# Four state-space layers, then a routed mixture-of-experts feed-forward block

A Trainium2 kernel in raw Bass, and a series of changes to it. Each change is traced through the code, then its result is given.

The kernel runs NL * NB = 32 state-space steps as a software pipeline over PE, ACT, DVE, Pool and SP, then a feed-forward phase of one shared and eight routed experts over eight batches. For the second phase ACT copies RAW into WH, and DVE and Pool subtract to form WL[0] and WL[1], one 512-column slice per expert. The raw weights' space is then reused: the three hr tiles lie over RAW[0], and es, eb, ec and acc lie over slices 0 to 3 of RAW[1]. In body_ff PE forms the products, ACT and DVE evacuate and weigh them, and Pool sums them into acc. Counting semaphores, most of them one per kind of event, order all of this, and many orders hold only through chains such as wl_p, dn_mm and eo_a.

## The inputs

The reference program's inputs, by name, type and shape:

~~~text
L0_attn_x: float32 [8, 512, 128]
L0_attn_W_in: float32 [4, 128, 776]
L0_attn_conv_w: float32 [4, 512, 4]
L0_attn_conv_b: float32 [4, 512]
L0_attn_dt_bias: float32 [4, 8]
L0_attn_A_log: float32 [4, 8]
L0_attn_D: float32 [4, 8]
L0_attn_gate_norm_w: float32 [4, 256]
L0_attn_W_out: float32 [4, 256, 128]
L0_attn_block_norm_w: float32 [4, 128]
L0_attn_final_norm_w: float32 [128]
L0_ffn_norm_weight: float32 [128]
L0_ffn_router_w: float32 [8, 128]
L0_ffn_sw1: float32 [128, 512]
L0_ffn_sb1: float32 [512]
L0_ffn_sw2: float32 [512, 128]
L0_ffn_sb2: float32 [128]
L0_ffn_ew1: float32 [8, 128, 512]
L0_ffn_eb1: float32 [8, 512]
L0_ffn_ew2: float32 [8, 512, 128]
L0_ffn_eb2: float32 [8, 128]
L0_c: float32 [8, 128]
L0_wmod: float32 [128, 768]
~~~

## The kernel

This version passes the check below. Parts that the changes do not touch are left out, as marked.

~~~python
import concourse.bass as bass
from concourse import mybir
from contextlib import ExitStack
F32 = mybir.dt.float32
BF16 = mybir.dt.bfloat16
F32R = mybir.dt.float32r
ACT = mybir.ActivationFunctionType
ALU = mybir.AluOpType
AX = mybir.AxisListType
P = 128
NB, L, DM = 8, 512, 128
NL, DI, NH, HD, DS = 4, 256, 8, 32, 128
CH = 128
NC = L // CH
NE, HE = 8, 512
STEPS = NL * NB
EXPLN = "natural_log_exp_and_others"
C_WDT, C_BNW, C_CW, C_CB, C_DTB, C_NA, C_D, C_GW = 0, 32, 33, 49, 53, 54, 55, 57
NPAR = 60
NX = NE + 1
HT = HE // P
F_B1, F_B2, F_NW, F_FW, F_RW = 0, NX * HT, NX * HT + NX, NX * HT + NX + 1, NX * HT + NX + 2
NPAR2 = F_RW + NE
K_ID, K_MASK, K_SEL, K_SELX = 0, 128, 640, 1664
K_SELD, K_M1, K_M2, K_EPS5, K_EPS8, K_TRI = 1920, 1952, 1953, 1954, 1955, 1956
NCST = K_TRI + 64
W_COL = [DI, DI + P, 2 * DI, 2 * DI + DS, 0, P]
X0, X1, TB, TC = 0, 1, 2, 3
TURN_BANK = [4, 6, 7, 4]
def wait(eng, sem, value):
    if isinstance(value, int) and value <= 0:
        return
    eng.wait_ge(sem, value)
def build(nc, x, w_in, w_out, par, cst, c_t, wmod, par2, w1, w2, out):
    ctx = ExitStack()
    with ctx:
        scope = [ctx]
        def sb(name, cols, dt=F32, parts=P):
            return scope[0].enter_context(nc.sbuf_tensor(name, [parts, cols], dt))
        def sem(name):
            return ctx.enter_context(nc.semaphore(name))
        bank = [ctx.enter_context(nc.psum_tensor(f"bank{i}", [P, 512], F32)) for i in range(8)]
        h = sb("h", NB * L)
        xT = sb("xT", NB * L)
        PAR = sb("PAR", NL * NPAR)
        CST = sb("CST", NCST)
        MOD = sb("MOD", 48)
# ... lines 48 to 57 left out
        RAW = [sb(f"RAW{w}", NX * HE) for w in range(2)]
        scope[0] = ExitStack()
        WA = [sb(f"WA{t}", P) for t in range(6)]
        WDT = sb("WDT", 32)
# ... lines 62 to 76 left out
        E = [sb(f"E{g}", 512) for g in range(2)]
        M = [sb(f"M{i}", 512) for i in range(4)]
        S = [None] + [sb(f"S{c}", DI) for c in range(1, NC)]
# ... lines 80 to 93 left out
        WH = [sb(f"WH{w}", NX * HE, F32R) for w in range(2)]
        WL = [sb(f"WL{w}", NX * HE, F32R) for w in range(2)]
# ... lines 96 to 104 left out
        CT = sb("CT", L, BF16, parts=32)
# ... lines 106 to 124 left out
        s_ffw, s_out = sem("ffw_in"), sem("out_done")
        wh_a, wl_v, wl_p, c3_v = sem("wh_a"), sem("wl_v"), sem("wl_p"), sem("c3_v")
        pa, pv, pm_mm = sem("prep_a"), sem("prep_v"), sem("prep_mm")
        u_mm, r_a, hi_v, lo_v, dn_mm = sem("u_mm"), sem("r_a"), sem("hi_v"), sem("lo_v"), sem("dn_mm")
# ... lines 129 to 139 left out
        def blocks(eng, body):
            body(0, prep=True)
            body(1, prep=True)
            with eng.Fori(2, NB - 1) as b:
                body(b, prep=True)
            body(NB - 1, prep=False)
        block = ctx.enter_context(nc.Block())
        @block.sync
        def _(sp):
            def rows(src, at, n):
                return src[bass.ds(at, P * n)].rearrange("(p n) -> p n", n=n)
            def load_input(q):
                sp.dma_start(xin[:, q * 1024:(q + 1) * 1024].rearrange("p (n d) -> p n d", d=DM),
                             x[q * 1024:(q + 1) * 1024, :].rearrange("(n p) d -> p n d", p=P)).then_inc(s_x[q], 16)
# ... lines 154 to 162 left out
            sp.dma_start(PAR2[:, :], par2).then_inc(s_ffw, 16)
            for w, src in enumerate((w1, w2)):
                sp.dma_start(RAW[w][:, :], src).then_inc(s_ffw, 16)
            def body(k, A, B, C, N):
# ... lines 167 to 185 left out
            def store(b):
                first_row = sp.snap(b * L)
                sp.wait_ge(ob_a, b + 1)
                sp.dma_start(out[bass.ds(first_row, L), :].rearrange("(s p) d -> p s d", p=P),
                             ob.rearrange("p (s d) -> p s d", s=4)).then_inc(s_out, 16)
# ... lines 191 to 195 left out
        def _(pe):
# ... lines 197 to 203 left out
            def turn_input(b, odd):
                for half, free in enumerate((hup, xt_ev)):
                    wait(pe, xn_v, 3 * b + 2 + half)
                    wait(pe, free, b - 1)
# ... lines 208 to 216 left out
            def body(k, A, B, C, N):
# ... lines 218 to 226 left out
                def project(t):
                    wait(pe, wa[t], 16 * (k + 1))
                    wait(pe, tap_v[t - 2], 4 * (k + 1))
                    mm(bank[t % 2][:, :], WA[t][:, :], hn[:, :], start=True, stop=True).then_inc(pj_mm, 1)
# ... lines 231 to 238 left out
                def project_out():
                    wait(pe, wos_a, 2 * (i2 + 1))
                    if B:
                        wait(pe, t_ev, 4 * j + 3)
                    mm(bank[7][:, :], WO[:, 0:DM], y2[0][:, :], start=True, stop=False)
                    mm(bank[7][:, :], WO[:, DM:2 * DM], y2[1][:, :], start=False, stop=True).then_inc(out_mm, 1)
                def turn(c):
# ... lines 246 to 254 left out
                    else:
                        wait(pe, t_ev, 4 * j + 1)
                    for n, t in enumerate((X0, X1, TB)):
                        ins = nc.tensor.transpose(bank[TURN_BANK[c]][:, n * P:(n + 1) * P],
                                                  xbc[t][:, c * CH:(c + 1) * CH], ident)
# ... lines 260 to 366 left out
                    else:
                        wait(pe, zc_a, 2 * k + 2)
                    project_early(k + 1, 1)
            def project_early(n, t):
                wait(pe, wa[t], 16 * (n + 1))
                wait(pe, hn_v, n + 1)
                mm(bank[t][:, :], WA[t][:, :], hn[:, :], start=True, stop=True).then_inc(pj_mm, 1)
            pe.wait_ge(const_v, 2)
            pe.wait_ge(hup, NB)
            pe.wait_ge(sqh_a, 1)
            mm(bank[0][:, :], mean128[:, :], sqh[:, :], start=True, stop=True).then_inc(ms_mm, 1)
            pe.wait_ge(const_v, 9)
            pe.wait_ge(rb_a, 1)
            pe.wait_ge(xt_ev, NB)
            project_early(0, 0)
            project_early(0, 1)
            steps(pe, body)
            def square_mean(n):
                wait(pe, pa, 11 * n + 1)
                wait(pe, pv, 25 * n)
                mm(bank[7][:, :], mean128[:, :], sqf[:, :], start=True, stop=True).then_inc(pm_mm, 1)
            def mean(n):
                wait(pe, pv, 25 * n + 2)
                wait(pe, pa, 11 * n + 2)
                wait(pe, ob_a, n - 1)
                mm(bank[7][:, :], mean128[:, :], xT[:, bass.ds(n * L, L)], start=True, stop=True).then_inc(pm_mm, 1)
            def variance(n):
                wait(pe, pa, 11 * n + 4)
                mm(bank[7][:, :], mean128[:, :], sqf[:, :], start=True, stop=True).then_inc(pm_mm, 1)
            def square_mean_2(n):
                wait(pe, pa, 11 * n + 7)
                mm(bank[7][:, :], mean128[:, :], sqf[:, :], start=True, stop=True).then_inc(pm_mm, 1)
            def logits(n):
                wait(pe, pv, 25 * n + 6)
                for c in range(4):
                    ins = mm(bank[7][:, 8 * c:8 * c + 8], nT[:, c * P:(c + 1) * P], PAR2[:, F_RW:F_RW + NE],
                             start=True, stop=True)
                ins.then_inc(pm_mm, 1)
            def turn_weights(n):
                wait(pe, pv, 25 * n + 24)
                for c in range(4):
                    ins = nc.tensor.transpose(bank[7][:, :].bitcast(BF16)[0:32, c * P:(c + 1) * P],
                                              C3[:, 32 * c:32 * c + 32], idb[:, :])
                ins.then_inc(pm_mm, 1)
            NEXT = {7: square_mean, 13: mean, 18: variance, 26: square_mean_2, 31: logits}
            OWN = {4: turn_weights}
            def body_ff(b, prep):
                first = isinstance(b, int) and b == 0
                for e in range(NX):
                    q = b * NX + e
                    down = not (first and e == 0)
                    ep = (e - 1) % NX
                    for t in range(HT):
                        if e == 0 and t == 0:
                            wait(pe, pv, 25 * b + 7)
                            wait(pe, pa, 11 * b + 10)
                        if first and t == 0:
                            wait(pe, wl_v, e + 1)
                        if t < HT - 1:
                            wait(pe, r_a, 2 * (HT - 1) * (q - 1) + 2 * t + 2)
                        else:
                            wait(pe, lo_v, HT * q)
                        w = slice(e * HE + t * P, e * HE + (t + 1) * P)
                        nh = nH[:, bass.ds((b % 2) * L, L)]
                        nl = nL[:, bass.ds((b % 2) * L, L)]
                        mm(bank[t][:, :], WH[0][:, w], nh, start=True, stop=False)
                        mm(bank[t][:, :], WL[0][:, w], nh, start=False, stop=False)
                        mm(bank[t][:, :], WH[0][:, w], nl, start=False, stop=True).then_inc(u_mm, 1)
                        if down:
                            down_product(q - 1, ep, t, first)
                        if prep and HT * e + t in NEXT:
                            NEXT[HT * e + t](b + 1)
                        if HT * e + t in OWN:
                            OWN[HT * e + t](b)
                        if HT * e + t == 10 and not first:
                            if prep:
                                wait(pe, pa, 11 * b + 13)
                            else:
                                wait(pe, pv, 25 * b + 25)
                            turn_out(b - 1)
                    if down and ep > 0:
                        wait(pe, ec_v, b * NE - 1 if e == 0 else b * NE + ep - 1)
                        if ep == 1:
                            wait(pe, pv, 25 * b + 25)
                        mm(bank[6][:, :], selb[0:32, (ep - 1) * P:ep * P], CT[:, :],
                           start=True, stop=True).then_inc(cb_mm, 1)
            def down_product(q, e, t, first):
                if t == 0:
                    wait(pe, eo_a, q if e == 0 else q - 1)
                    if first:
                        wait(pe, wl_p, e + 1)
                if t < HT - 1:
                    wait(pe, r_a, 2 * (HT - 1) * q + 2 * t + 1)
                else:
                    wait(pe, hi_v, q + 1)
                w = slice(e * HE + t * P, e * HE + (t + 1) * P)
                dst = bank[4 + e % 2]
                mm(dst[:, :], WH[1][:, w], hH[t][:, :], start=(t == 0), stop=False)
                mm(dst[:, :], WL[1][:, w], hH[t][:, :], start=False, stop=False)
                wait(pe, lo_v, HT * q + t + 1)
                mm(dst[:, :], WH[1][:, w], hL[t][:, :], start=False, stop=(t == HT - 1)).then_inc(dn_mm, 1)
            def turn_out(b):
                wait(pe, fo_v, b + 1)
                for c in range(4):
                    ins = nc.tensor.transpose(bank[7][:, c * P:(c + 1) * P], fo[:, c * P:(c + 1) * P], ident)
                ins.then_inc(ft_mm, 1)
            pe.wait_ge(s_ffw, 48)
            pe.wait_ge(fin_v, 4 * STEPS)
            pe.wait_ge(o_v, STEPS)
            for e in range(NX):
                ins = mm(bank[7][:, e:e + 1], RAW[1][:, e * HE + (HT - 1) * P:(e + 1) * HE],
                         PAR2[:, F_B1 + HT * e + HT - 1:F_B1 + HT * e + HT], start=True, stop=True)
            ins.then_inc(bc_mm, 1)
            pe.wait_ge(b2_v, 2)
            for piece in NEXT.values():
                piece(0)
            blocks(pe, body_ff)
            for t in range(HT):
# ... lines 485 to 490 left out
        def _(act):
# ... lines 492 to 513 left out
            def norm_square(n):
                wait(act, dt_mm, n)
                f(WDT[:, :], PAR[:, bass.ds(n // NB * NPAR + C_WDT, 32)], ACT.Copy).then_inc(wdt_a, 1)
                wait(act, hup, n + 1)
                wait(act, ms_mm, n)
                f(sqh[:, :], h[:, bass.ds(n % NB * L, L)], ACT.Square).then_inc(sqh_a, 1)
            def norm_root(n):
                wait(act, ms_mm, n + 1)
                wait(act, hn_v, n)
                f(lnm[:, :], bank[0][:, :], ACT.Ln, bias=eps5).then_inc(rb_a, 1)
                wait(act, rb_a, 2 * n + 1)
                f(rB[:, :], lnm[:, :], ACT.Exp, scale=-0.5).then_inc(rb_a, 1)
            def body(k, A, B, C, N):
                j, i2 = k - 1, k - 2
                def decay_exp(i):
                    wait(act, d_mm, 8 * j + i + 1)
                    wait(act, m_v, 8 * j + i - 1)
                    f(E[i % 2][:, :], bank[2 + i % 2][:, :], ACT.Exp).then_inc(e_a, 1)
                def turned(c):
                    wait(act, t_mm, 4 * j + c + 1)
                    if c == 0:
                        wait(act, px_p, 7 * j)
                        wait(act, st_mm, 2 * j)
                    f(xtok[c][:, :], bank[TURN_BANK[c]][:, 0:384], ACT.Copy).then_inc(t_ev, 1)
# ... lines 538 to 571 left out
                    f(ecs[:, :], cum[:, :], ACT.Exp, scale=-1.0, bias=cum[:, CH - 1:CH]).then_inc(dta_a, 1)
                if N:
                    norm_square(k + 1)
                if B:
                    for i in range(4, 6):
                        decay_exp(i)
                if A:
                    wait(act, silu_a, 6 * k)
                    wait(act, pj_mm, 6 * k + 5)
                    f(zraw[0][:, :], bank[0][:, :], ACT.Copy).then_inc(zc_a, 1)
                if B:
                    wait(act, s_wo, 16 * (j + 1))
                    wait(act, out_mm, j)
                    gw = act.snap(j // NB * NPAR + C_GW)
                    for t in range(2):
                        f(WO[:, t * DM:(t + 1) * DM], WO_raw[:, t * DM:(t + 1) * DM], ACT.Copy,
                          scale=PAR[:, bass.ds(gw + t, 1)]).then_inc(wos_a, 1)
                    for i in range(6, 8):
                        decay_exp(i)
                if N:
                    norm_root(k + 1)
                if A:
                    wait(act, pj_mm, 6 * k + 6)
                    f(zraw[1][:, :], bank[1][:, :], ACT.Copy).then_inc(zc_a, 1)
                    wait(act, tr_mm, k + 1)
                    wait(act, px_p, 7 * k)
                    wait(act, dta_a, 6 * k)
                    f(DTW[:, :], bank[0][:, 0:288], ACT.Copy).then_inc(dta_a, 1)
                if B:
                    wait(act, e2_mm, 2 * j + 1)
                    wait(act, fin_v, 4 * j)
                    f(E2[0][:, :], bank[1][:, 128:512], ACT.Exp).then_inc(e2_a, 1)
                    wait(act, e2_mm, 2 * j + 2)
                    f(E2[1][:, :], bank[4][:, 128:512], ACT.Exp).then_inc(e2_a, 1)
                if A:
                    wait(act, dta_a, 6 * k + 5)
                    wait(act, s_v, 5 * k - 1)
                    f(dec[:, :], DTW[:, 2 * P:], ACT.Exp).then_inc(dta_a, 1)
                    for t in (X0, X1, TB, TC):
                        wait(act, tap_v[t], 4 * (k + 1))
                        if t == X0:
                            wait(act, t_mm, 4 * k)
                            wait(act, dx_v, 2 * k)
                        elif t == TC:
                            wait(act, yi_mm, 2 * k)
                        f(xbc[t][:, :], cv[t][:, :], ACT.Silu).then_inc(silu_a, 1)
                    for t in range(2):
                        if t == 0:
                            wait(act, zc_a, 2 * k + 2)
                        wait(act, fin_p, 4 * (k - 1))
                        f(zs[:, bass.ds((k % 2) * 2 * L + t * L, L)], zraw[t][:, :], ACT.Silu).then_inc(silu_a, 1)
            norm_square(0)
            norm_root(0)
            steps(act, body)
            act.wait_ge(s_ffw, 48)
            act.wait_ge(hup, NB + STEPS)
            act.wait_ge(fin_v, 4 * STEPS)
            def split(e):
                for w in range(2):
                    cs = slice(e * HE, (e + 1) * HE)
                    f(WH[w][:, cs], RAW[w][:, cs], ACT.Copy).then_inc(wh_a, 1)
            def root(n, count, eps):
                f(lnf[:, :], bank[7][:, :], ACT.Ln, bias=eps).then_inc(pa, 1)
                wait(act, pa, 11 * n + count)
                f(rf[:, :], lnf[:, :], ACT.Exp, scale=-0.5).then_inc(pa, 1)
            def square_h(n):
                f(sqf[:, :], h[:, bass.ds(n * L, L)], ACT.Square).then_inc(pa, 1)
            def root_h(n):
                wait(act, pm_mm, 6 * n + 1)
                root(n, 2, eps5)
            def square_x(n):
                wait(act, pv, 25 * n + 3)
                f(sqf[:, :], nT[:, :], ACT.Square).then_inc(pa, 1)
            def root_x(n):
                wait(act, pm_mm, 6 * n + 3)
                root(n, 5, eps5)
            def square_m(n):
                wait(act, pv, 25 * n + 5)
                f(sqf[:, :], nT[:, :], ACT.Square).then_inc(pa, 1)
            def root_m(n):
                wait(act, pm_mm, 6 * n + 4)
                root(n, 8, eps8)
            def halve(n):
                wait(act, pv, 25 * n + 6)
                f(nH[:, bass.ds((n % 2) * L, L)], nT[:, :], ACT.Copy).then_inc(pa, 1)
            def exp_logits(n):
                wait(act, pm_mm, 6 * n + 5)
                f(pr[:, :], bank[7][:, 0:32], ACT.Exp, scale=-1.0).then_inc(pa, 1)
            NEXT = {2: square_h, 8: root_h, 16: square_x, 20: root_x, 24: square_m, 28: root_m, 30: halve, 33: exp_logits}
            def finish(q, e):
                wait(act, dn_mm, HT * (q + 1))
                f(es if e == 0 else eb, bank[4 + e % 2][:, :], ACT.Identity, bias=B2[:, e:e + 1]).then_inc(eo_a, 1)
            def body_ff(b, prep):
                first = isinstance(b, int) and b == 0
                for e in range(NX):
                    q = b * NX + e
                    for t in range(HT):
                        if t < HT - 1:
                            bias = PAR2[:, F_B1 + HT * e + t:F_B1 + HT * e + t + 1]
                            wait(act, u_mm, HT * q + t + 1)
                            wait(act, dn_mm, HT * (q - 1) + t + 1)
                            f(hH[t][:, :], bank[t][:, :], ACT.Relu, bias=bias).then_inc(r_a, 1)
                            wait(act, lo_v, HT * (q - 1) + t + 1)
                            f(hr[t], bank[t][:, :], ACT.Relu, bias=bias).then_inc(r_a, 1)
                        if prep and HT * e + t in NEXT:
                            NEXT[HT * e + t](b + 1)
                        if HT * e + t == 12 and not first:
                            copy_out(b - 1)
                    if not (first and e == 0):
                        ep = (e - 1) % NX
                        if ep == 0:
                            if not first:
                                wait(act, acc_p, NE * (b - 1) + 1)
                        elif ep == 1:
                            if not first:
                                wait(act, ec_v, NE * b)
                        else:
                            wait(act, ec_v, NE * b + ep - 1 if e > 0 else NE * b - 1)
                        finish(q - 1, ep)
            def copy_out(b):
                wait(act, ft_mm, b + 1)
                wait(act, s_out, 16 * b)
                f(ob, bank[7][:, :], ACT.Copy).then_inc(ob_a, 1)
            for e, piece in enumerate(NEXT.values()):
                piece(0)
                split(e)
            split(NX - 1)
            act.wait_ge(b2_v, 2)
            act.wait_ge(wl_v, HT - 1)
            blocks(act, body_ff)
            wait(act, ec_v, NE * NB - 1)
            finish(NB * NX - 1, NX - 1)
            copy_out(NB - 1)
        @block.vector
        def _(dve):
            tt, ts, stt = nc.vector.tensor_tensor, nc.vector.tensor_scalar, nc.vector.scalar_tensor_tensor
            cp = nc.vector.tensor_copy
            nc.vector.memset(mean128[:, :], 1.0 / DM).then_inc(const_v, 1)
            nc.vector.memset(mean256[:, :], 1.0 / DI).then_inc(const_v, 1)
            nc.vector.memset(ones_row[:, :], 1.0).then_inc(const_v, 1)
            nc.vector.memset(onesb[:, :], 1.0).then_inc(const_v, 1)
            dve.wait_ge(s_cst, 16)
            cp(idb[:, :], ident).then_inc(const_v, 1)
            cp(maskb[:, :], CST[:, K_MASK:K_MASK + 512]).then_inc(const_v, 1)
            cp(selb[:, :], CST[:, K_SEL:K_SEL + 1024]).then_inc(const_v, 1)
            ts(nselb[:, :], CST[:, K_SEL:K_SEL + 1024], -1.0, None, ALU.mult).then_inc(const_v, 1)
            cp(selxb[:, :], CST[:, K_SELX:K_SELX + 256]).then_inc(const_v, 1)
            for n in range(32):
                if n % 8 == 0:
                    dve.wait_ge(s_x[n // 8], 16)
                nc.vector.bn_stats(bst[:, 6 * n:6 * n + 6], xin[:, n * P:(n + 1) * P]).then_inc(bn_v, 1)
            dve.wait_ge(bn_v, 32)
            for n in range(32):
                nc.vector.bn_aggr(mv[:, 2 * n:2 * n + 2], bst[:, 6 * n:6 * n + 6]).then_inc(bn_v, 1)
            dve.wait_ge(mod_mm, 1)
            dve.wait_ge(rstd_a, 1)
            cp(MOD[:, :], bank[4][:, 0:48]).then_inc(mod_v, 1)
            ts(PAR[:, :].rearrange("p (l n) -> p l n", n=NPAR)[:, :, C_NA],
               PAR[:, :].rearrange("p (l n) -> p l n", n=NPAR)[:, :, C_NA], -1.0, None, ALU.mult).then_inc(const_p, 1)
            dve.wait_ge(mod_v, 1)
            m3 = MOD[:, :].rearrange("p (a i b) -> p a i b", a=2, i=3)
            g2 = gsg[:, :].rearrange("p (a b) -> p a b", a=2)
            ts(m3[:, :, 1, :], m3[:, :, 1, :], 1.0, None, ALU.add).then_inc(mod_v, 1)
            ts(g2, m3[:, :, 2, :], 0.0, 2.0, ALU.is_ge, ALU.mult).then_inc(mod_v, 1)
            dve.wait_ge(mod_v, 3)
            ts(g2, g2, -1.0, None, ALU.add).then_inc(mod_v, 1)
            dve.wait_ge(mod_v, 4)
            tt(m3[:, :, 2, :], m3[:, :, 2, :], g2, ALU.mult).then_inc(mod_v, 1)
            dve.wait_ge(mod_v, 5)
            stt(out=m3[:, :, 2, :], in0=m3[:, :, 2, :], scalar=0.25, in1=g2, op0=ALU.max, op1=ALU.mult).then_inc(mod_v, 1)
            dve.wait_ge(rstd_a, 3)
            mvv = mv[:, :].rearrange("p (n two) -> p n two", two=2)
            def normalise(b, odd):
                xb = xin[:, bass.ds(b * L, L)]
                xnv = xn[2 * odd][:, :].rearrange("p (n d) -> p n d", d=DM)
                mean = mv[:, bass.ds(b * 8, 8)].rearrange("p (n two) -> p n two", two=2)[:, :, 0:1].to_broadcast([P, 4, DM])
                rs = rstd[:, bass.ds(b * 4, 4)].unsqueeze(2).to_broadcast([P, 4, DM])
                wait(dve, xt_mm, 2 * b - 2)
                tt(xnv, xb.rearrange("p (n d) -> p n d", d=DM), mean, ALU.subtract).then_inc(xn_v, 1)
                wait(dve, xn_v, 3 * b + 1)
                tt(xnv, xnv, rs, ALU.mult).then_inc(xn_v, 1)
                cp(xn[2 * odd + 1][:, :], xb).then_inc(xn_v, 1)
            normalise(0, 0)
            normalise(1, 1)
            with dve.Fori(1, NB // 2) as i:
                normalise(2 * i, 0)
# ... lines 758 to 786 left out
                def through(t):
                    wait(dve, silu_a, 6 * j + 1 + t)
                    wait(dve, fin_p, 4 * j - 2 + 2 * t)
                    ts(yt[t][:, :], xbc[t][:, :], PAR[:, bass.ds(pj + C_D + t, 1)], None, ALU.mult).then_inc(dx_v, 1)
                def softplus():
                    wait(dve, dta_a, 6 * k + 3)
                    wait(dve, tr_mm, k)
                    stt(out=dt_[:, :], in0=u[:, :], scalar=0.0, in1=ln1[:, :], op0=ALU.max, op1=ALU.add).then_inc(dtc_v, 1)
                def step_decay():
                    wait(dve, dtc_v, 11 * k + 2)
                    ts(dA[:, :], dt_[:, :], PAR[:, bass.ds(pk + C_NA, 1)], None, ALU.mult).then_inc(dtc_v, 1)
                def running_sum():
                    wait(dve, dtc_v, 11 * k + 3)
                    nc.vector.tensor_tensor_scan(cum[:, :], ones_row[:, :], dA[:, :], 0.0, ALU.mult, ALU.add).then_inc(dtc_v, 1)
                def part_0():
                    wait(dve, dtc_v, 11 * k + 4)
                    cp(p0[:, :], cum[:, :]).then_inc(dtc_v, 1)
                def rest_1():
                    wait(dve, dtc_v, 11 * k + 5)
                    stt(out=r1[:, :], in0=p0[:, :], scalar=CST[:, K_M1:K_M1 + 1], in1=cum[:, :],
                        op0=ALU.mult, op1=ALU.add).then_inc(dtc_v, 1)
                def part_1():
                    wait(dve, dtc_v, 11 * k + 6)
                    cp(p1[:, :], r1[:, :]).then_inc(dtc_v, 1)
                def rest_2():
                    wait(dve, dtc_v, 11 * k + 7)
                    stt(out=r2[:, :], in0=p1[:, :], scalar=CST[:, K_M2:K_M2 + 1], in1=r1[:, :],
                        op0=ALU.mult, op1=ALU.add).then_inc(dtc_v, 1)
                def part_2():
                    wait(dve, dtc_v, 11 * k + 8)
                    wait(dve, p4_in, 64 * k)
                    cp(p2[:, :], r2[:, :]).then_inc(dtc_v, 1)
                def decay_to_end():
                    wait(dve, dta_a, 6 * k + 4)
                    tt(wdec[:, :], dt_[:, :], ecs[:, :], ALU.mult).then_inc(dtc_v, 1)
                def chunk_decay():
                    wait(dve, dtc_v, 11 * k + 9)
                    ts(spend[:, :], CST[:, K_SELD:K_SELD + 32], p2[:, CH - 1:CH], None, ALU.mult).then_inc(dtc_v, 1)
                def scale_out():
                    wait(dve, out_mm, i2 + 1)
                    wait(dve, ry_a, 2 * i2 + 2)
                    wait(dve, hup, NB + i2)
                    tt(o_sb[:, :], bank[7][:, :], rY[:, :], ALU.mult).then_inc(o_v, 1)
# ... lines 830 to 908 left out
            def norm_apply(n):
                wait(dve, rb_a, 2 * n + 2)
                wait(dve, pj_mm, 6 * n)
                stt(out=hn[:, :], in0=h[:, bass.ds(n % NB * L, L)], scalar=PAR[:, bass.ds(n // NB * NPAR + C_BNW, 1)],
                    in1=rB[:, :], op0=ALU.mult, op1=ALU.mult).then_inc(hn_v, 1)
# ... lines 914 to 924 left out
            def v(ins, n=0, own=None):
                ins.then_inc(pv, 1)
                if own:
                    wait(dve, pv, 25 * n + own)
            def four(t):
                return t[:, :].rearrange("p (s e) -> p s e", s=4)
            def pairs(t):
                return t[:, :].rearrange("p (s e f) -> p s e f", s=4, e=NE)
            def add_mamba(n):
                xb = xT[:, bass.ds(n * L, L)]
                wait(dve, pa, 11 * n + 3)
                wait(dve, pv, 25 * n - 18)
                v(stt(out=nT[:, :], in0=h[:, bass.ds(n * L, L)], scalar=gaf[:, bass.ds(n, 1)], in1=rf[:, :],
                      op0=ALU.mult, op1=ALU.mult), n, 1)
                v(tt(xb, nT[:, :], xb, ALU.add), n, 2)
            def centre(n):
                wait(dve, pm_mm, 6 * n + 2)
                v(tt(nT[:, :], xT[:, bass.ds(n * L, L)], bank[7][:, :], ALU.subtract))
            def modulate(n):
                wait(dve, pa, 11 * n + 6)
                v(tt(nT[:, :], nT[:, :], rf[:, :], ALU.mult), n, 4)
                v(ts(nT[:, :], nT[:, :], MOD[:, bass.ds(n + 32, 1)], MOD[:, bass.ds(n + 24, 1)], ALU.mult, ALU.add))
            def scale(n):
                wait(dve, pa, 11 * n + 9)
                v(stt(out=nT[:, :], in0=nT[:, :], scalar=PAR2[:, F_NW:F_NW + 1], in1=rf[:, :], op0=ALU.mult, op1=ALU.mult))
            def halve(n):
                par = bass.ds((n % 2) * L, L)
                wait(dve, pa, 11 * n + 10)
                v(tt(nL[:, par], nT[:, :], nH[:, par].bitcast(F32), ALU.subtract))
            def sigmoid(n):
                wait(dve, pa, 11 * n + 11)
                v(ts(prx[:, :], pr[:, :], 1.0, None, ALU.add), n, 8)
                v(nc.vector.reciprocal(pm[:, :], prx[:, :]), n, 9)
            def rank(n):
                inner, outer = four(pm).unsqueeze(2).to_broadcast([P, 4, NE, NE]), four(pm).unsqueeze(3).to_broadcast([P, 4, NE, NE])
                tri = CST[:, K_TRI:K_TRI + 64].rearrange("p (e f) -> p e f", e=NE).unsqueeze(1).to_broadcast([P, 4, NE, NE])
                v(tt(pairs(cgt), inner, outer, ALU.is_gt))
                v(tt(pairs(ceq), inner, outer, ALU.is_equal), n, 11)
                v(tt(pairs(ceq), pairs(ceq), tri, ALU.mult), n, 12)
            def rank_2(n):
                v(tt(cgt[:, :], cgt[:, :], ceq[:, :], ALU.add), n, 13)
                v(nc.vector.tensor_reduce(rnk[:, :], cgt[:, :].rearrange("p (q f) -> p q f", f=NE), AX.X, ALU.add), n, 14)
            def routing(n):
                v(stt(out=pm[:, :], in0=rnk[:, :], scalar=1.5, in1=pm[:, :], op0=ALU.is_lt, op1=ALU.mult), n, 15)
                v(nc.vector.tensor_reduce(csum[:, :], four(pm), AX.X, ALU.add), n, 16)
                v(ts(csum[:, :], csum[:, :], 1e-6, None, ALU.add), n, 17)
                v(nc.vector.reciprocal(csum[:, :], csum[:, :]), n, 18)
                v(tt(four(cmb), four(pm), csum[:, :].unsqueeze(2).to_broadcast([P, 4, NE]), ALU.mult), n, 19)
# ... lines 973 to 978 left out
                v(tt(four(cr), four(cr), c3[:, :, 1, :], ALU.subtract), n, 23)
                v(cp(c3[:, :, 2, :], four(cr)))
            def weights_in(n):
                wait(dve, pm_mm, 6 * n + 6)
                wait(dve, cb_mm, NE * n)
                v(cp(CT[:, :], bank[7][:, :].bitcast(BF16)[0:32, 0:L]))
            NEXT = {9: add_mamba, 14: centre, 22: modulate, 29: scale, 31: halve, 33: sigmoid, 34: rank, 35: rank_2}
            OWN = {0: routing, 1: parts, 5: weights_in}
            def weigh(q, b, e):
                count = NE * b + e
                wait(dve, cb_mm, count)
                wait(dve, eo_a, q + 1)
                wait(dve, acc_p, count - 1)
                tt(ec, bank[6][:, :], eb, ALU.mult).then_inc(ec_v, 1)
            def finish(b):
                wait(dve, acc_p, NE * (b + 1))
                wait(dve, ft_mm, b)
                stt(out=fo, in0=acc, scalar=MOD[:, bass.ds(b + 40, 1)], in1=xT[:, bass.ds(b * L, L)],
                    op0=ALU.mult, op1=ALU.add).then_inc(fo_v, 1)
            def body_ff(b, prep):
                first = isinstance(b, int) and b == 0
                for e in range(NX):
                    q = b * NX + e
                    for t in range(HT):
                        if t < HT - 1:
                            wait(dve, r_a, 2 * (HT - 1) * q + 2 * t + 2)
                            wait(dve, dn_mm, HT * (q - 1) + t + 1)
                            tt(hL[t][:, :], hr[t], hH[t][:, :].bitcast(F32), ALU.subtract).then_inc(lo_v, 1)
                        else:
                            neg = nb1[:, e:e + 1]
                            wait(dve, u_mm, HT * q + t + 1)
                            wait(dve, dn_mm, HT * q)
                            ts(hH[t][:, :], bank[t][:, :], neg, None, ALU.max).then_inc(hi_v, 1)
                            wait(dve, hi_v, q + 1)
                            stt(out=hL[t][:, :], in0=bank[t][:, :], scalar=neg, in1=hH[t][:, :].bitcast(F32),
                                op0=ALU.max, op1=ALU.subtract).then_inc(lo_v, 1)
                        if t == 0:
                            if e > 2:
                                weigh(q - 2, b, e - 2)
                            elif e == 0 and not first:
                                weigh(q - 2, b - 1, NE - 1)
                            elif e == 1 and not first:
                                weigh(q - 2, b - 1, NE)
                            elif e == 2 and not first:
                                finish(b - 1)
                        if prep and HT * e + t in NEXT:
                            NEXT[HT * e + t](b + 1)
                        if HT * e + t in OWN:
                            OWN[HT * e + t](b)
            def split(e):
                cs = slice(e * HE, (e + 1) * HE)
                wait(dve, wh_a, 2 * e + 1)
                tt(WL[0][:, cs], RAW[0][:, cs], WH[0][:, cs].bitcast(F32), ALU.subtract).then_inc(wl_v, 1)
            for e, piece in enumerate(NEXT.values()):
                piece(0)
                split(e)
            split(NX - 1)
            dve.wait_ge(wl_p, 3)
            blocks(dve, body_ff)
            weigh(NB * NX - 2, NB - 1, NE - 1)
            weigh(NB * NX - 1, NB - 1, NE)
            finish(NB - 1)
        @block.gpsimd
        def _(pool):
            tt = nc.gpsimd.tensor_tensor
            def body(k, A, B, C, N):
                j, i2 = k - 1, k - 2
                if B:
                    wait(pool, dta_a, 6 * j + 5)
                    for c in range(NC):
                        xv = xtok[c][:, 0:DI].rearrange("p (h d) -> p h d", h=NH)
                        wait(pool, t_ev, 4 * j + c + 1)
                        wait(pool, y_mm, 4 * j - 3 + c)
                        tt(dtx[c][:, :].rearrange("p (h d) -> p h d", h=NH), xv,
                           DTW[:, 32 * c:32 * c + NH].unsqueeze(2).to_broadcast([P, NH, HD]), ALU.mult).then_inc(px_p, 1)
                        if c < NC - 1:
                            if c == 0:
                                wait(pool, st_mm, 2 * j)
                            tt(xw[c][:, :].rearrange("p (h d) -> p h d", h=NH), xv,
                               DTW[:, P + 32 * c:P + 32 * c + NH].unsqueeze(2).to_broadcast([P, NH, HD]),
                               ALU.mult).then_inc(px_p, 1)
                if C:
                    hb = h[:, bass.ds(i2 % NB * L, L)]
                    wait(pool, o_v, i2 + 1)
                    tt(hb, hb, o_sb[:, :], ALU.add).then_inc(hup, 1)
                if B:
                    for t in range(2):
                        wait(pool, fin_v, 4 * j + 3 + t)
                        tt(yt[t][:, 128:512], yt[t][:, 128:512], ti[t][:, :], ALU.add).then_inc(fin_p, 1)
                        wait(pool, fin_p, 4 * j + 1 + 2 * t)
                        wait(pool, silu_a, 6 * j + 5 + t)
                        wait(pool, out_mm, j)
                        tt(y2[t][:, :], yt[t][:, :], zs[:, bass.ds((j % 2) * 2 * L + t * L, L)], ALU.mult).then_inc(fin_p, 1)
            steps(pool, body)
            for e in range(NX):
                cs = slice(e * HE, (e + 1) * HE)
                wait(pool, wh_a, 2 * e + 2)
                tt(WL[1][:, cs], RAW[1][:, cs], WH[1][:, cs].bitcast(F32), ALU.subtract).then_inc(wl_p, 1)
            pool.wait_ge(wl_p, NX)
            def add_expert(e, b):
                wait(pool, ec_v, NE * b + e)
                if e == 1:
                    wait(pool, eo_a, NX * b + 1)
                    wait(pool, fo_v, b)
                    tt(acc, es, ec, ALU.add).then_inc(acc_p, 1)
                else:
                    wait(pool, acc_p, NE * b + e - 1)
                    tt(acc, acc, ec, ALU.add).then_inc(acc_p, 1)
            for e in range(1, NX):
                add_expert(e, 0)
            with pool.Fori(1, NB) as b:
                for e in range(1, NX):
                    add_expert(e, b)
def constants():
    import numpy as np
    c = np.zeros((P, NCST), np.float32)
    p, t = np.arange(P)[:, None], np.arange(P)[None, :]
    c[:, K_ID:K_ID + P] = p == t
    c[:, K_MASK:K_MASK + 512] = np.tile(np.where(t >= p, 0.0, -1e30), (1, 4))
    row, head = p % 32, p % 8
    used = row < 24
    c[:, K_SEL:K_SEL + 1024] = used & (head == np.arange(1024)[None, :] // P)
    c[:, K_SELX:K_SELX + 256] = used & (head == np.arange(256)[None, :] // HD)
    q = np.arange(32)[None, :]
    c[:, K_SELD:K_SELD + 32] = used & (head == q % 8) & (p // 32 == q // 8)
    c[:, K_M1] = -(row[:, 0] >= 8).astype(np.float32)
    c[:, K_M2] = -(row[:, 0] >= 16).astype(np.float32)
    c[:, K_EPS5], c[:, K_EPS8] = 1e-5, 1e-8
    e = np.arange(64)[None, :]
    c[:, K_TRI:K_TRI + 64] = (e % 8) < (e // 8)
    return c
def parameters(v):
    import numpy as np
    out = np.zeros((P, NL, NPAR), np.float32)
    w_dt = v["L0_attn_W_in"][:, :, 768:776]
    for part in range(3):
        out[:, :, C_WDT + 8 * part:C_WDT + 8 * part + 8] = w_dt.transpose(1, 0, 2)
        for c in range(NC):
            q = 32 * c + 8 * part
            out[q:q + 8, :, C_DTB] = v["L0_attn_dt_bias"].T
            out[q:q + 8, :, C_NA] = v["L0_attn_A_log"].T
    out[:, :, C_BNW] = v["L0_attn_block_norm_w"].T
    cw = v["L0_attn_conv_w"].reshape(NL, 4, P, 4)
    out[:, :, C_CW:C_CW + 16] = cw.transpose(2, 0, 1, 3).reshape(P, NL, 16)
    out[:, :, C_CB:C_CB + 4] = v["L0_attn_conv_b"].reshape(NL, 4, P).transpose(2, 0, 1)
    out[:, :, C_D:C_D + 2] = np.repeat(v["L0_attn_D"], HD, axis=1).reshape(NL, 2, P).transpose(2, 0, 1)
    out[:, :, C_GW:C_GW + 2] = v["L0_attn_gate_norm_w"].reshape(NL, 2, P).transpose(2, 0, 1)
    return out.reshape(P, NL * NPAR)
def feed_forward(v):
    import numpy as np
    out = np.zeros((P, NPAR2), np.float32)
    b1 = np.concatenate([v["L0_ffn_sb1"][None], v["L0_ffn_eb1"]])
    out[:, F_B1:F_B1 + NX * HT] = b1.reshape(NX * HT, P).T
    out[:, F_B2:F_B2 + NX] = np.concatenate([v["L0_ffn_sb2"][None], v["L0_ffn_eb2"]]).T
    out[:, F_NW] = v["L0_ffn_norm_weight"]
    out[:, F_FW] = v["L0_attn_final_norm_w"]
# ... lines 1135 to 1139 left out
def projection(v):
    import numpy as np
    return np.stack([v["L0_attn_W_in"][:, :, c:c + P] for c in W_COL], axis=1).reshape(-1)
def kernel(**inputs):
# ... lines 1144 to 1162 left out
    args = [nc.dram_tensor(n, a.shape, mybir.dt.from_np(a.dtype), kind="ExternalInput").ap() for n, a in arrays.items()]
    out = nc.dram_tensor("out", (NB * L, DM), F32, kind="ExternalOutput").ap()
# ... lines 1165 to 1168 left out
~~~

## The check

Each version is built for the chip and then run in the instruction-level simulator with its race detector on. The run must end, and the outputs must be finite and agree with the reference within bounds. A version can fail by a data race (a PSUM bank conflict among them), a semaphore race, a deadlock, NaN or inf, wrong values, a read of memory that it has not written, or a refusal by the build. The simulator fills memory that was never written with NaN and refuses most reads of bytes that still belong to an earlier tile.

## Change 1, to the kernel above

~~~diff
--- before.py
+++ after.py
@@ -697,7 +697,6 @@
                 split(e)
             split(NX - 1)
             act.wait_ge(b2_v, 2)
-            act.wait_ge(wl_v, HT - 1)
             blocks(act, body_ff)
             wait(act, ec_v, NE * NB - 1)
             finish(NB * NX - 1, NX - 1)
@@ -1074,7 +1073,6 @@
                 cs = slice(e * HE, (e + 1) * HE)
                 wait(pool, wh_a, 2 * e + 2)
                 tt(WL[1][:, cs], RAW[1][:, cs], WH[1][:, cs].bitcast(F32), ALU.subtract).then_inc(wl_p, 1)
-            pool.wait_ge(wl_p, NX)
             def add_expert(e, b):
                 wait(pool, ec_v, NE * b + e)
                 if e == 1:
~~~

The change removes ACT's wait for wl_v to reach HT - 1 before body_ff and Pool's wait for wl_p to reach NX before add_expert. Two things are to be checked: whether DVE's split has read every RAW[0] byte that hr reuses before ACT writes hr, and whether Pool's subtractions have read every RAW[1] byte that acc reuses before add_expert writes acc.

ACT first writes `hr[t]` after `wait(act, u_mm, HT * q + t + 1)`, here u_mm 1. PE's first product waits for pv 7, which is DVE's halve, queued behind split(0) to split(3) on a strict FIFO. Four slices of RAW[0] are read against the three that the removed wait asked for, so hr is safe.

Pool's subtraction for e reads slice e of RAW[1] and raises wl_p to e + 1. With es, eb and ec live on slices 0 to 2, acc lies on slice 3 and needs wl_p 4. add_expert(1, 0) waits for ec_v 1 and eo_a 1. DVE raises ec_v at q = 3, t = 0, after `dve.wait_ge(wl_p, 3)` and after dn_mm 9, whose product waited for wl_p 3. Nothing asks for 4.

By the Trainium skill's GPSIMD page each core finishes its share of one instruction before the next, so a chip keeps this order. The race detector demands a semaphore, and acc's write races with Pool's read of RAW[1].

Verdict: it fails with a data race.

Result: the version failed with a data race.

~~~text
RaceCondition: Single-core race (core 0)
WRITE(RAW1) without proper synchronization with prior op READ(RAW1) which is Pool instruction #393, but this WRITE is only synchronized with Pool instructions through #392.
Prior Instruction I-7301 :  PL TensorTensor wait:S[wh_a]>=8 out=[dt.float32r@WL1_set+1536:[[4608, 128], [1, 512]]] in=[dt.float32@RAW1_set+1536:[[4608, 128], [1, 512]], dt.float32@WH1_set+1536:[[4608, 128], [1, 512]]] op=AluOpType.subtract  update:S[wl_p]++1
Current Instruction I-7314 :  PL TensorTensor wait:S[eo_a]>=1 out=[dt.float32@RAW1_set+1536:[[4608, 128], [1, 512]]] in=[dt.float32@RAW1_set:[[4608, 128], [1, 512]], dt.float32@RAW1_set+1024:[[4608, 128], [1, 512]]] op=AluOpType.add  update:S[acc_p]++1
~~~

## Change 2, to the kernel above

~~~diff
--- before.py
+++ after.py
@@ -1033,7 +1033,6 @@
                 piece(0)
                 split(e)
             split(NX - 1)
-            dve.wait_ge(wl_p, 3)
             blocks(dve, body_ff)
             weigh(NB * NX - 2, NB - 1, NE - 1)
             weigh(NB * NX - 1, NB - 1, NE)
~~~

The change removes DVE's wait for wl_p to reach 3, which stood between its last split and body_ff. Two things are to be checked: whether Pool has read every RAW[1] byte that ec or fo reuses before weigh or finish on DVE writes it, and whether dn_mm still orders ACT's writes of es and eb after Pool's reads of any bytes they share with RAW[1].

DVE first writes ec in weigh(1, 0, 1), at q = 3, t = 0. Just before it stands `wait(dve, dn_mm, HT * (q - 1) + t + 1)`, which is dn_mm 9. The ninth dn_mm is PE's down_product for q = 2, t = 0, and that call passed `wait(pe, wl_p, e + 1)` with e = 2, so wl_p is 3. Pool has then read slices 0 to 2 of RAW[1], and ec lies on slice 2. For fo, finish waits for acc_p 8, and every acc_p comes after `pool.wait_ge(wl_p, NX)`, so all nine subtractions are complete.

ACT writes es in finish(0, 0) after dn_mm 4. Those four products follow PE's wait for wl_p 1, and es lies on slice 0. ACT writes eb first in finish(1, 1) after dn_mm 8, behind PE's wait for wl_p 2, and eb lies on slice 1. PE's matmuls complete in program order, so each dn_mm count carries its wl_p count to ACT. Every tile is written after the read of its own slice.

Verdict: it passes the check.

Result: the version passed the check.

## Change 3, on top of change 2

~~~diff
--- before.py
+++ after.py
@@ -697,7 +697,6 @@
                 split(e)
             split(NX - 1)
             act.wait_ge(b2_v, 2)
-            act.wait_ge(wl_v, HT - 1)
             blocks(act, body_ff)
             wait(act, ec_v, NE * NB - 1)
             finish(NB * NX - 1, NX - 1)
@@ -1073,7 +1072,6 @@
                 cs = slice(e * HE, (e + 1) * HE)
                 wait(pool, wh_a, 2 * e + 2)
                 tt(WL[1][:, cs], RAW[1][:, cs], WH[1][:, cs].bitcast(F32), ALU.subtract).then_inc(wl_p, 1)
-            pool.wait_ge(wl_p, NX)
             def add_expert(e, b):
                 wait(pool, ec_v, NE * b + e)
                 if e == 1:
~~~

With DVE's wait on wl_p already gone, the change also removes ACT's wait on wl_v before body_ff and Pool's wait on wl_p before add_expert. Two things are to be checked: whether Pool's subtractions have read every RAW[1] byte that acc reuses before add_expert writes acc, and whether DVE's split has read every RAW[0] byte that hr reuses before ACT writes hr.

Pool's subtraction for e reads slice e of RAW[1] and then raises wl_p to e + 1. es, eb and ec are live beside acc on slices 0 to 2, and acc lies on slice 3, so its bytes are free at wl_p 4. add_expert(1, 0) waits for ec_v 1 and eo_a 1, with no wait on Pool's own count. DVE raises ec_v in weigh at q = 3, t = 0, after dn_mm 9. That product is down_product for q = 2, which waited for wl_p 3. PE asks for wl_p 4 only one expert later. The chain stops at 3, so acc's write has no semaphore after Pool's read of slice 3: a data race on RAW[1].

On a chip each GpSimd core serves the same partitions in both instructions and takes them in turn, so only the race detector's rule is broken.

ACT writes hr after u_mm 1. PE's product waits for pv 7, DVE's halve, queued in FIFO behind split(0) to split(3). Those four reads cover the three that the removed wl_v wait asked for.

Verdict: it fails with a data race.

Result: the version failed with a data race.

~~~text
RaceCondition: Single-core race (core 0)
WRITE(RAW1) without proper synchronization with prior op READ(RAW1) which is Pool instruction #393, but this WRITE is only synchronized with Pool instructions through #392.
Prior Instruction I-7300 :  PL TensorTensor wait:S[wh_a]>=8 out=[dt.float32r@WL1_set+1536:[[4608, 128], [1, 512]]] in=[dt.float32@RAW1_set+1536:[[4608, 128], [1, 512]], dt.float32@WH1_set+1536:[[4608, 128], [1, 512]]] op=AluOpType.subtract  update:S[wl_p]++1
Current Instruction I-7313 :  PL TensorTensor wait:S[eo_a]>=1 out=[dt.float32@RAW1_set+1536:[[4608, 128], [1, 512]]] in=[dt.float32@RAW1_set:[[4608, 128], [1, 512]], dt.float32@RAW1_set+1024:[[4608, 128], [1, 512]]] op=AluOpType.add  update:S[acc_p]++1
~~~

## Change 4, to the kernel above

~~~diff
--- before.py
+++ after.py
@@ -421,7 +421,7 @@
                             wait(pe, pv, 25 * b + 7)
                             wait(pe, pa, 11 * b + 10)
                         if first and t == 0:
-                            wait(pe, wl_v, e + 1)
+                            wait(pe, wl_v, 2 * e + 1)
                         if t < HT - 1:
                             wait(pe, r_a, 2 * (HT - 1) * (q - 1) + 2 * t + 2)
                         else:
~~~

In PE's body_ff for the first batch, the wait on wl_v before expert e's products asks for 2 * e + 1 where it asked for e + 1. Two things are to be checked: whether the WH[0] and WL[0] slices of expert e are complete once that wait is met, and whether DVE raises wl_v to 2 * e + 1 for every e below NX without itself waiting on those products.

DVE's split(e) waits for wh_a 2 * e + 1, the count after ACT's copy of `RAW[0]` slice e, writes WL[0] slice e and adds 1 to wl_v. A count of e + 1 therefore already means that both slices of expert e are complete. Asking for 2 * e + 1 asks for at least that much, so no product reads an unfinished slice.

split runs for e = 0 to 8, ahead of body_ff and without waiting for its products, so wl_v ends at 9. PE asks for 1, 3, 5, 7 and 9 at e = 0 to 4, then for 11 at e = 5. Nothing raises wl_v again.

PE parks with five experts issued, u_mm at 20. ACT needs u_mm 21 for q = 5 and stops with r_a at 30. DVE needs r_a 32 at q = 5, t = 0, before weigh, so ec_v stays at 2. Pool needs ec_v 3 for add_expert(3, 0). SP's store needs ob_a 1, which lies further along ACT's queue. No engine can move: a deadlock.

Verdict: it deadlocks.

Result: the version deadlocked.

~~~text
DeadlockException: Deadlock detected!
simulate(): machine quiescent with 5 timeline(s) still parked — deadlock:
  The program has branches, so an instruction said to be still to come may never run.
  Core 0: PE is stuck at I-1557 (EventSemaphore, just before kernel.py:432): wl_v (Sem167) is 9 and must be >= 11. Everything found on this core that adds to it has run; DVE I-5939 (TensorTensor, kernel.py:1031) is the last in program order.
  Core 0: SP is stuck at I-222 (DMACopy, kernel.py:189): ob_a (Sem186) is 0 and must be >= 1. ACT I-4179 (Activation, kernel.py:694) would add 1, but comes 90 instructions after I-4029, where ACT is stuck; 3 more instructions would add to it.
[cut]
~~~
